# Two layers: causal attention with routed FFN, then chunked recurrent update

A Trainium2 kernel in raw Bass, and a series of changes to it. Each change is traced through the code, then its result is given.

The kernel processes `SEQS` sequences of 512 tokens in a software pipeline: in one iteration `run` prepares the next sequence (projections, row maxima, expert gates), does the attention of the current one and the second layer of the previous one. Each engine has its own program but walks `run` in the same order of five steps with ten units each. In attention `s_unit` forms scores whose row maxima over the causal keys enter `qst` from row `MAXROW` on, `e_unit` forms masked scores minus maxima in the two banks of `ps_e`, the scalar engine writes their `Exp` to `prob`, and `pv` multiplies with `vaug`. All order between engines comes from semaphores that count up over the whole kernel: `Seq.count(per, k)` gives the threshold for sequence c as c * per + k, and `after` skips thresholds that nothing has to reach. `ss_ready` and `rn_ready` each carry one extra increment from the preparation of the centroids.

## The kernel

This version passes the check below. Parts that the changes do not touch are left out, as marked.

~~~python
from contextlib import ExitStack
import concourse.bass as bass
from concourse import mybir
ALU = mybir.AluOpType
ACT = mybir.ActivationFunctionType
F32 = mybir.dt.float32
BF16 = mybir.dt.bfloat16
AX_X = mybir.AxisListType.X
P = 128
HEADS, HD = 16, 8
EXPERTS, HID = 8, 64
DS = 64
LR = 0.01
LN_EPS = 1e-5
NORM_EPS = 1e-12
NEG = -1e30
PARTS = 3
PAIRS = PARTS * PARTS * HD
MAXROW = 96
GROUPS, GH = 4, 4
UNITS = 10
LEVELS = 7
A_FILLS = 16
A_XNT, A_Q, A_K, A_LOGIT, A_GT, A_H, A_GB, A_OUT, A_V, A_MT = 0, 1, 2, 3, 4, 5, 9, 13, 14, 15
# ... lines 25 to 27 left out
def c0_a(k):
    return 4 + 2 * (k - 1)
def c0_d(k):
    return 5 + 2 * (k - 1)
def c1_dt(k):
    return 4 + (k - 1)
def c0_r(c):
    return 17 + 3 * (c - 1)
def c0_u(c):
    return 15 if c == 0 else 18 + 3 * (c - 1)
def c0_s(c):
    return 16 if c == 0 else 19 + 3 * (c - 1)
PLAN = {
# ... lines 41 to 51 left out
}
PLAN_NEXT = ("ln1_stats", "ln1_norm", "xnt", "q", "k", "v", "logits", "gates", "gt", "h0", "h1", "h2", "h3", "gelu",
             "gb0", "gb1", "gb2", "gb3", "out", "m_rows")
PLAN_CURRENT = ("pv0", "pv1", "pv2", "yt", "x1")
class Seq:
    def __init__(self, pair, c):
        self.pair, self.c, self.parity = pair, c, c % 2
    def count(self, per, k):
        if self.pair is None:
            return self.c * per + k
        return self.pair * (2 * per) + (self.c * per + k)
    def index(self):
        return self.c if self.pair is None else self.pair * 2 + self.c
def after(eng, sem, value):
    if not (isinstance(value, int) and value <= 0):
        eng.wait_ge(sem, value)
def two_layers(nc, x_in, W_dq, W_uq, W_dkv, W_uk, W_uv, W_o, w1_in, b1_in, w2_in, b2_in, cent_in, route_in,
               Wk_in, bk_in, Wv_in, bv_in, Wq_in, bq_in, gamma_in, beta_in, sign_in, out):
    SEQS, TOK, D = x_in.shape
    NT = TOK // P
    QL = W_dq.shape[0]
    KVL = W_dkv.shape[0]
    NC = EXPERTS * HID // P
    assert D == P and NT == 4 and SEQS % 2 == 0 and NC == 4
    with ExitStack() as ctx:
        def sb(name, shape, dt=F32):
            return ctx.enter_context(nc.sbuf_tensor(name, shape, dt))
        def psum(name, shape, dt=F32):
            return ctx.enter_context(nc.psum_tensor(name, shape, dt))
        def sem(name):
            return ctx.enter_context(nc.semaphore(name))
# ... lines 83 to 189 left out
        max_scratch = nc.dram_tensor("max_scratch", (PARTS * 32, TOK), BF16).ap()
        scratch = nc.dram_tensor("split_scratch", (2, PARTS, P, TOK), BF16).ap()
        names = """const_ready mask_step loaded prep_pe prep_out prep_out2 prep_sign stack_zeroed
        x_loaded scratch_written stack_loaded mscratch_written mrow_loaded stored
        a_filled a_emptied c0_filled c0_emptied c1_filled c1_emptied pv_used yt_filled v_emptied
        s_filled s_emptied e_filled e_emptied
        stats0 stats1 stats2 mv0 mv1 mv2 var0 var1 var2 rstd0 rstd1 rstd2 norm0 norm1 norm2
        ss_ready ssm_ready rn_ready hi_ready mid_ready parts_ready
        cos_ready top_ready keep_ready dlt_ready ex_ready gm_ready gsum_ready grec_ready gate_ready
        ghi_ready grest_ready gmid_ready gparts_ready gelu_ready tg_ready
        nm_ready mhi_ready mrest_ready mmid_ready mparts_ready
        rden_ready attg_ready x1_ready
        dtmp_ready inv1_ready pair_ready tf_ready syg_ready out_ready""".split()
        S = {n: sem(n) for n in names}
        block = ctx.enter_context(nc.Block())
        fences = [0]
        def settled(eng, sem, value):
            eng.wait_ge(sem, value)
            if not isinstance(value, int):
                fences[0] += 1
                spot = fence[0:1, fences[0]:fences[0] + 1]
                eng.tensor_tensor(spot, ident[0:1, 0:1], ident[0:1, 0:1], ALU.mult)
        def bcast(ap, axis, n):
            ap = ap.unsqueeze(axis)
            shape = list(ap.shape)
            shape[axis] = n
            return ap.to_broadcast(shape)
        def run(eng, pieces, unit):
            def iteration(nxt, cur, prev):
                if "start" in pieces and nxt is not None:
                    pieces["start"](nxt)
                for step in range(GROUPS + 1):
                    for u in range(UNITS):
                        unit(cur if step < GROUPS else None, step, nxt if step > 0 else None, step - 1, u)
                        for name in PLAN.get((step, u), []):
                            of = nxt if name in PLAN_NEXT else cur if name in PLAN_CURRENT else prev
                            if of is not None and name in pieces:
                                if name in ("pv0", "pv1"):
                                    pieces[name](of, step if u >= 5 else step - 1)
                                elif name in ("pv2", "yt"):
                                    pieces[name](of, step - 1)
                                else:
                                    pieces[name](of)
            def last(prev):
                for step in range(GROUPS + 1):
                    for u in range(UNITS):
                        for name in PLAN.get((step, u), []):
                            if name not in PLAN_NEXT + PLAN_CURRENT and name in pieces:
                                pieces[name](prev)
            def first(nxt):
                iteration(nxt, None, None)
            first(Seq(None, 0))
            iteration(Seq(None, 1), Seq(None, 0), None)
            with eng.Fori(0, (SEQS - 2) // 2) as pair:
                for odd in range(2):
                    iteration(Seq(pair, 2 + odd), Seq(pair, 1 + odd), Seq(pair, odd))
            iteration(None, Seq(None, SEQS - 1), Seq(None, SEQS - 2))
            last(Seq(None, SEQS - 1))
        x_view = x_in.rearrange("b (i p) d -> b p i d", p=P)
        out_view = out.rearrange("b (i p) d -> b p i d", p=P)
        def row(v):
            return v.rearrange("(o d) -> o d", o=1)
# ... lines 252 to 262 left out
        LOADED = 16 * (len(loads) + len(zero_loads))
        @block.sync
        def _(sp):
            for dst, src in loads:
                sp.dma_start(dst, src).then_inc(S["loaded"], 16)
            sp.wait_ge(S["stack_zeroed"], 1)
            for dst, src in zero_loads:
                sp.dma_start(dst, src).then_inc(S["loaded"], 16)
            def start(b):
                after(sp, S["x1_ready"], b.count(1, -1))
                sp.dma_start(x_sb[b.parity][:, :, :], x_view[b.index()] if b.pair is None else
                             x_view[bass.ds(b.index(), 1)].rearrange("o p i d -> (o p) i d")).then_inc(S["x_loaded"], 16)
            def k(b):
                for n in range(2):
                    after(sp, S["stack_loaded"], b.count(192, 0))
                    sp.wait_ge(S["parts_ready"], b.count(2, n + 1))
                    sp.dma_start(scratch[n].rearrange("r s q -> s r q"), parts[n][:, :, :]).then_inc(S["scratch_written"], 16)
                after(sp, S["e_filled"], b.count(GROUPS * UNITS, -GROUPS * UNITS))
                sp.wait_ge(S["scratch_written"], b.count(32, 32))
                q_rows = scratch[0].rearrange("r (d h) q -> (r d) (h q)", d=HD)
                k_rows = scratch[1].rearrange("r (d h) q -> (r d) (h q)", d=HD)
                n3 = PARTS * HD
                for s in range(PARTS):
                    sp.dma_start(qst[b.parity][n3 * s:n3 * s + n3, :, :].rearrange("p h q -> p (h q)"), q_rows,
                                 max_dma_last_dim=4096).then_inc(S["stack_loaded"], 16)
                    for r in range(PARTS):
                        lo = n3 * s + HD * r
                        sp.dma_start(kst[b.parity][lo:lo + HD, :, :].rearrange("p h q -> p (h q)"), k_rows[HD * s:HD * s + HD, :],
                                     max_dma_last_dim=4096).then_inc(S["stack_loaded"], 16)
            def m_rows(b):
                sp.wait_ge(S["a_emptied"], b.count(A_FILLS, A_MT + 1))
                sp.dma_start(max_scratch, mrow[:, :]).then_inc(S["mscratch_written"], 16)
                sp.wait_ge(S["mscratch_written"], b.count(16, 16))
                sp.dma_start(qst[b.parity][MAXROW:MAXROW + PARTS, :, :].rearrange("r h q -> r (h q)"),
                             max_scratch.rearrange("(r h) q -> r h q", r=PARTS)[:, 0:HEADS, :].rearrange("r h q -> r (h q)"), max_dma_last_dim=2048).then_inc(S["mrow_loaded"], 16)
            def c_out(b):
                sp.wait_ge(S["out_ready"], b.count(1, 1))
                sp.dma_start(out_view[b.index()] if b.pair is None else
                             out_view[bass.ds(b.index(), 1)].rearrange("o p i d -> (o p) i d"), out_sb[:, :, :]).then_inc(S["stored"], 16)
            run(sp, {"start": start, "k": k, "m_rows": m_rows, "c_out": c_out}, lambda *a: None)
            sp.wait_ge(S["stored"], 16 * SEQS)
        @block.gpsimd
        def _(pool):
            g = nc.gpsimd
            steps = [0]
            def chain(ins):
                steps[0] += 1
                ins.then_inc(S["mask_step"], 1)
                pool.wait_ge(S["mask_step"], steps[0])
            chain(g.memset(b2f[:, :], 0.0))
            chain(g.memset(vecs[:, :], 0.0))
            chain(g.memset(vkrow[:, :], 0.0))
            for p in range(2):
                chain(g.memset(qst[p][64:P, :, :], 0.0))
                chain(g.memset(kst[p][64:P, :, :], 0.0))
                chain(g.memset(kst[p][MAXROW:MAXROW + PARTS, :, :], 1.0))
            g.memset(halfpow[:, :], -0.5).then_inc(S["stack_zeroed"], 1)
            chain(g.memset(ident[:, :], 0.0))
            chain(g.affine_select(out=ident[:, :], in_=ident[:, :], compare_op=ALU.not_equal, fill=1.0, base=0,
                                  pattern=[[-1, P]], channel_multiplier=1))
            chain(g.tensor_copy(identb[:, :], ident[:, :]))
            chain(g.memset(ones_row[:, :], 1.0))
            g.memset(state[:, :], 0.0).then_inc(S["const_ready"], 1)
            chain(g.memset(vaug[:, :, :, :], 0.0))
            chain(g.memset(vaug[:, :, :, HD:HD + 1], 1.0))
# ... lines 328 to 348 left out
            for lv in range(LEVELS):
# ... lines 350 to 355 left out
                chain(g.affine_select(out=half, in_=half, compare_op=ALU.is_ge, fill=0.0, base=s - 1,
                                      pattern=[[2 * s, nb], [0, s]], channel_multiplier=-1))
            g.memset(wkT[:, DS:P], 0.0).then_inc(S["const_ready"], 1)
            g.memset(wqT[:, DS:P], 0.0).then_inc(S["const_ready"], 1)
            g.memset(wvk[:, P + DS:2 * P], 0.0).then_inc(S["const_ready"], 1)
            pool.wait_ge(S["ss_ready"], 1)
            chain(g.tensor_scalar(cent_rn[:, 0:1], cent_ss[:, :], NORM_EPS * NORM_EPS, None, ALU.max))
            g.tensor_tensor(cent_rn[:, 1:2], cent_rn[:, 0:1], halfpow[0:EXPERTS, 0:1], ALU.pow).then_inc(S["rn_ready"], 1)
            def ln_rstd(n, b):
                settled(pool, S[f"mv{n}"], b.count(NT, NT))
                g.tensor_scalar(vare[n][:, :], mv[n][:, :, 1], LN_EPS, None, ALU.add).then_inc(S[f"var{n}"], 1)
                pool.wait_ge(S[f"var{n}"], b.count(1, 1))
                g.tensor_tensor(rstd[n][:, :], vare[n][:, :], halfpow[:, :], ALU.pow).then_inc(S[f"rstd{n}"], 1)
            def split_rest(n, b):
                settled(pool, S["a_emptied"], b.count(A_FILLS, A_Q + n + 1))
                g.tensor_copy(parts[n][:, 1, :], rest[n]).then_inc(S["mid_ready"], 1)
                pool.wait_ge(S["mid_ready"], b.count(2, n + 1))
                g.tensor_tensor(parts[n][:, 2, :], rest[n], parts[n][:, 1, :], ALU.subtract).then_inc(S["parts_ready"], 1)
            def token_norms(b):
                settled(pool, S["ss_ready"], b.count(NT, NT + 1))
                g.tensor_scalar(ssm[:, :], ss[:, :], NORM_EPS * NORM_EPS, None, ALU.max).then_inc(S["ssm_ready"], 1)
                pool.wait_ge(S["ssm_ready"], b.count(1, 1))
                g.tensor_tensor(rn[:, :], ssm[:, :], halfpow[:, :], ALU.pow).then_inc(S["rn_ready"], 1)
            def gates(b):
                settled(pool, S["gate_ready"], b.count(1, 1))
                g.tensor_copy(gparts[:, :, 0, :], gate[:, :, :]).then_inc(S["ghi_ready"], 1)
                pool.wait_ge(S["ghi_ready"], b.count(1, 1))
                g.tensor_tensor(grest[:, :, :], gate[:, :, :], gparts[:, :, 0, :], ALU.subtract).then_inc(S["grest_ready"], 1)
                settled(pool, S["grest_ready"], b.count(1, 1))
                g.tensor_copy(gparts[:, :, 1, :], grest[:, :, :]).then_inc(S["gmid_ready"], 1)
                pool.wait_ge(S["gmid_ready"], b.count(1, 1))
                g.tensor_tensor(gparts[:, :, 2, :], grest[:, :, :], gparts[:, :, 1, :], ALU.subtract).then_inc(S["gparts_ready"], 1)
            def m_rows(b):
                settled(pool, S["nm_ready"], b.count(1, 1))
                g.tensor_copy(mparts[:, :, 0, 0:HEADS], nm[:, :, :]).then_inc(S["mhi_ready"], 1)
                pool.wait_ge(S["mhi_ready"], b.count(1, 1))
                g.tensor_tensor(nmrest[:, :, :], nm[:, :, :], mparts[:, :, 0, 0:HEADS], ALU.subtract).then_inc(S["mrest_ready"], 1)
                settled(pool, S["mrest_ready"], b.count(1, 1))
                g.tensor_copy(mparts[:, :, 1, 0:HEADS], nmrest[:, :, :]).then_inc(S["mmid_ready"], 1)
                pool.wait_ge(S["mmid_ready"], b.count(1, 1))
                g.tensor_tensor(mparts[:, :, 2, 0:HEADS], nmrest[:, :, :], mparts[:, :, 1, 0:HEADS], ALU.subtract).then_inc(S["mparts_ready"], 1)
            def x1_piece(b):
                p = b.parity
                pool.wait_ge(S["v_emptied"], b.count(2 * GROUPS, 2 * GROUPS))
                g.tensor_tensor(att[:, :, :], att[:, :, :], gate_out[p][:, :, :], ALU.mult).then_inc(S["attg_ready"], 1)
                pool.wait_ge(S["attg_ready"], b.count(1, 1))
                after(pool, S["out_ready"], b.count(1, -1))
                g.tensor_tensor(x1[p][:, :, :], x_sb[p][:, :, :], att[:, :, :], ALU.add).then_inc(S["x1_ready"], 1)
            def c_gram(b):
                eye = bcast(ident[:, :], 1, NT)
                pool.wait_ge(S["c0_emptied"], b.count(C0_FILLS, C0_GRAM + 1))
                for n, (mask, dst) in enumerate(((lowmask0[:, :], inv[1]), (upmask[:, 0, :], invT[1]))):
                    g.tensor_tensor((sy, syg)[n][:, :, :], gram[:, :, :], bcast(mask, 1, NT), ALU.mult).then_inc(S["dtmp_ready"], 1)
                    pool.wait_ge(S["dtmp_ready"], b.count(2, n + 1))
                    g.tensor_tensor(dst[:, :, :], eye, (sy, syg)[n][:, :, :], ALU.subtract).then_inc(S["inv1_ready"], 1)
                pairs(b, 1)
                pairs(b, 2)
            def pairs(b, lv):
                if lv < LEVELS:
                    if lv > 2:
                        pool.wait_ge(S["c0_filled"], b.count(C0_FILLS, c0_a(lv - 2) + 1))
                    g.tensor_tensor(pair_up[lv % 2][:, :, :], gram[:, :, :], bcast(upmask[:, lv, :], 1, NT), ALU.mult)\
                        .then_inc(S["pair_ready"], 1)
            def c_out(b):
                pool.wait_ge(S["c1_emptied"], b.count(C1_FILLS, C1_Y + 1))
                g.tensor_tensor(syg[:, :, :], sy[:, :, :], tF[:, :].rearrange("p (i d) -> p i d", i=NT), ALU.mult)\
                    .then_inc(S["syg_ready"], 1)
                pool.wait_ge(S["syg_ready"], b.count(1, 1))
                after(pool, S["stored"], b.count(16, 0))
                g.tensor_tensor(out_sb[:, :, :], x1[b.parity][:, :, :], syg[:, :, :], ALU.add).then_inc(S["out_ready"], 1)
            levels = {f"lev_d{lv}": lambda b, lv=lv: pairs(b, lv + 2) for lv in range(1, LEVELS)}
            run(pool, levels | {"ln1_norm": lambda b: ln_rstd(0, b), "ln2_norm": lambda b: ln_rstd(1, b), "ln3_norm": lambda b: ln_rstd(2, b),
                       "q": lambda b: split_rest(0, b), "k": lambda b: split_rest(1, b), "xnt": token_norms, "gates": gates,
                       "m_rows": m_rows, "x1": x1_piece, "c_gram": c_gram, "c_out": c_out}, lambda *a: None)
        @block.tensor
        def _(pe):
            mm, tr = nc.tensor.matmul, nc.tensor.transpose
            pe.wait_ge(S["const_ready"], 1)
            pe.wait_ge(S["loaded"], LOADED)
            done = [0]
            def prep(ins, need=None):
                done[0] += 1
                ins.then_inc(S["prep_pe"], 1)
            def ready(n):
                pe.wait_ge(S["prep_out"], n)
            prep(tr(ps_a[0:QL, 0:P], nat["uq"][:, :], ident[:, :]))
            prep(tr(ps_c0[:, 0:P], nat["o"][:, :], ident[:, :]))
# ... lines 443 to 460 left out
            ready(PREP_OUT)
            pe.wait_ge(S["const_ready"], 4)
            def a_fill(b, n):
                after(pe, S["a_emptied"], b.count(A_FILLS, n))
            def c0_fill(b, n):
                after(pe, S["c0_emptied"], b.count(C0_FILLS, n))
            def c1_fill(b, n):
                after(pe, S["c1_emptied"], b.count(C1_FILLS, n))
            def tok(i):
                return slice(i * P, (i + 1) * P)
            def xnt(b):
                a_fill(b, A_XNT)
                pe.wait_ge(S["norm0"], b.count(NT, NT))
                for i in range(NT):
                    last = tr(ps_a[:, tok(i)], xn[:, i, :], ident[:, :])
                last.then_inc(S["a_filled"], 1)
            def qk(b, n):
                a_fill(b, A_Q + n)
                mm(ps_a[:, :], (w_q, w_k)[n][:, :], xnT[:, :], start=True, stop=True).then_inc(S["a_filled"], 1)
# ... lines 480 to 484 left out
            def logits(b):
                a_fill(b, A_LOGIT)
                for i in range(NT):
                    last = mm(ps_a[:, 16 * i:16 * i + 16], xnT[:, tok(i)], rwT[:, :], start=True, stop=True)
                last.then_inc(S["a_filled"], 1)
# ... lines 490 to 496 left out
            def h(b, c):
                a_fill(b, A_H + c)
                mm(ps_a[:, :], w1s[:, 2 * c:2 * c + 2, :].rearrange("p e f -> p (e f)"), xnT[:, :], start=True, stop=True)\
                    .then_inc(S["a_filled"], 1)
            def gb(b, c):
                a_fill(b, A_GB + c)
                mm(ps_a[:, :], pick[:, c, :], gT[:, :], start=True, stop=True).then_inc(S["a_filled"], 1)
            def out_piece(b):
# ... lines 505 to 512 left out
                last.then_inc(S["a_filled"], 1)
            def m_rows(b):
                a_fill(b, A_MT)
                pe.wait_ge(S["mparts_ready"], b.count(1, 1))
                for i in range(NT):
                    last = tr(ps_a[:, :].bitcast(BF16)[0:PARTS * 32, tok(i)],
                              mparts[:, i, :, :].rearrange("p r h -> p (r h)"), identb[:, :])
                last.then_inc(S["a_filled"], 1)
            def unit(cur, grp, nxt, mgrp, u):
                if cur is not None:
                    e_unit(cur, grp, u)
                if nxt is not None:
                    s_unit(nxt, mgrp, u)
            def e_unit(b, grp, u):
                q, k = qst[b.parity], kst[b.parity]
                bank = u % 2
                after(pe, S["e_emptied"], b.count(GROUPS * UNITS, UNITS * grp + u - 1))
                if grp == 0 and u == 0:
                    pe.wait_ge(S["stack_loaded"], b.count(192, 192))
                    pe.wait_ge(S["mrow_loaded"], b.count(16, 16))
                todo = [(u, 0, 0)] if u < 4 else [(u - 4, 1, 0), (u - 4, 3, 384)] if u < 8 else \
                    [(2 * (u - 8), 2, 0), (2 * (u - 8) + 1, 2, 256)]
                if u < 4:
                    diag = ps_e[:, bank, 0:P].rearrange("p (a c) -> p a c", a=1)
                else:
                    step = 384 if u < 8 else 256
                    diag = ps_e[:, bank, :].rearrange("p (a c) -> p a c", c=P)[:, 0:step // P + 1:step // P, :]
                mm(diag, negmask[:, :], bcast(identb[:, :], 1, len(todo)), start=True, stop=False, skip_group_check=True)
                for hh, j, at in todo:
                    hd = GH * grp + hh
                    last = mm(ps_e[:, bank, at:at + TOK - P * j], k[:, hd, tok(j)], q[:, hd, P * j:TOK],
                              start=False, stop=True, skip_group_check=True)
                last.then_inc(S["e_filled"], 1)
            def s_unit(b, grp, u):
                q, k = qst[b.parity], kst[b.parity]
                bank = u % 2
                after(pe, S["s_emptied"], b.count(GROUPS * UNITS, UNITS * grp + u - 1))
                if grp == 0 and u == 0:
                    pe.wait_ge(S["stack_loaded"], b.count(192, 192))
                diag = u < NT
                if diag:
                    mm(ps_s[:, bank, :].rearrange("p (a c) -> p a c", a=GH), identb[:, :], bcast(negmask[:, :], 1, GH),
                       start=True, stop=False, skip_group_check=True)
                i, keys, hds = S_UNIT[u]
                for n, hh in enumerate(hds):
                    w = keys[1] - keys[0]
                    hd = GH * grp + hh
                    last = mm(ps_s[:, bank, w * n:w * (n + 1)], q[0:MAXROW, hd, tok(i)], k[0:MAXROW, hd, keys[0]:keys[1]],
                              start=(n == 0 and not diag), stop=True, skip_group_check=True)
                last.then_inc(S["s_filled"], 1)
            def pv(b, grp, piece):
                if piece == 0:
                    after(pe, S["v_emptied"], b.count(2 * GROUPS, 2 * grp))
                    if grp == 0:
                        pe.wait_ge(S["a_emptied"], b.count(A_FILLS, A_V + 1))
                pe.wait_ge(S["e_emptied"], b.count(GROUPS * UNITS, UNITS * grp + (4, 8, 10)[piece]))
                for j, u0, at in (((0, 0, 0),), ((1, 4, 0), (3, 4, 384)), ((2, 8, 0),))[piece]:
                    for hh in range(GH):
                        u, o = (u0 + hh, at) if j != 2 else (u0 + hh // 2, 256 * (hh % 2))
                        last = mm(ps_v[32 * hh:32 * hh + 32, P * j:TOK], vaug[:, j, GH * grp + hh, :],
                                  prob[:, u, o:o + TOK - P * j], start=(j == 0), stop=(j == 2), skip_group_check=True)
                last.then_inc(S["pv_used"], 1)
            def yt(b, grp):
                pe.wait_ge(S["v_emptied"], b.count(2 * GROUPS, 2 * grp + 1))
                for i in range(NT):
                    last = tr(ps_v[:, tok(i)], yT[:, tok(i)], ident[:, :])
                last.then_inc(S["yt_filled"], 1)
            def c_xn2t(b):
                c0_fill(b, C0_XN2T)
                pe.wait_ge(S["norm1"], b.count(NT, NT))
                for i in range(NT):
                    last = tr(ps_c0[:, tok(i)], xn2[:, i, :], ident[:, :])
                last.then_inc(S["c0_filled"], 1)
            def c_ht(b):
                c1_fill(b, C1_HT)
                pe.wait_ge(S["norm2"], b.count(NT, NT))
                for i in range(NT):
                    last = tr(ps_c1[:, tok(i)], hn[:, i, :], ident[:, :])
                last.then_inc(S["c1_filled"], 1)
            def c_kt(b):
                c0_fill(b, C0_KT)
                pe.wait_ge(S["c1_emptied"], b.count(C1_FILLS, C1_HT + 1))
                mm(ps_c0[:, :], wkT[:, :], hT[:, :], start=True, stop=True).then_inc(S["c0_filled"], 1)
            def c_qt(b):
                c1_fill(b, C1_QT)
                mm(ps_c1[:, :], wqT[:, :], hT[:, :], start=True, stop=True).then_inc(S["c1_filled"], 1)
# ... lines 599 to 622 left out
            def lev_d(b, lv):
                c1_fill(b, c1_dt(lv))
                pe.wait_ge(S["c0_emptied"], b.count(C0_FILLS, c0_a(lv) + 1))
                for i in range(NT):
                    last = mm(ps_c1[:, tok(i)], ablk[:, i, :], invT[lv % 2][:, i, :], start=True, stop=True)
                last.then_inc(S["c1_filled"], 1)
                if lv < LEVELS - 1:
                    c0_fill(b, c0_d(lv))
                    for i in range(NT):
                        last = mm(ps_c0[:, tok(i)], invT[lv % 2][:, i, :], ablk[:, i, :], start=True, stop=True)
                    last.then_inc(S["c0_filled"], 1)
# ... lines 634 to 638 left out
            def c_r(b, c):
                c0_fill(b, c0_r(c))
                mm(ps_c0[:, 0:P], kT[:, tok(c)], state[:, :], start=True, stop=True).then_inc(S["c0_filled"], 1)
            def c_u(b, c):
                c0_fill(b, c0_u(c))
                if c == 0:
                    pe.wait_ge(S["c1_emptied"], b.count(C1_FILLS, c1_dt(LEVELS - 1) + 1))
                mm(ps_c0[:, 0:P], invT[LEVELS % 2][:, c, :], vk[:, 0, 0:P] if c == 0 else rhs[:, :], start=True, stop=True)\
                    .then_inc(S["c0_filled"], 1)
            def c_y(b, c):
                if c == 0:
                    c1_fill(b, C1_Y)
                pe.wait_ge(S["c0_emptied"], b.count(C0_FILLS, c0_u(c) + 1))
                if c > 0:
                    mm(ps_c1[:, tok(c)], qT[:, tok(c)], state[:, :], start=False, stop=False, skip_group_check=True)
# ... lines 654 to 668 left out
                pieces[f"c_r{c}"] = lambda b, c=c: c_r(b, c)
                pieces[f"c_u{c}"] = lambda b, c=c: c_u(b, c)
                pieces[f"c_y{c}"] = lambda b, c=c: c_y(b, c)
            run(pe, pieces, unit)
        @block.scalar
        def _(act):
            af = nc.scalar.activation
            copy = nc.scalar.copy
            sqrt_hd = float(HD) ** 0.5
            act.wait_ge(S["loaded"], LOADED)
            af(cent_sq[:, :], nat["cent"][:, :], ACT.Square, accum_out=cent_ss[:, :]).then_inc(S["ss_ready"], 1)
            def prep(n, dst, src, scale=None):
                act.wait_ge(S["prep_pe"], n)
                (copy(dst, src) if scale is None else nc.scalar.mul(dst, src, scale)).then_inc(S["prep_out"], 1)
            perm = lambda w: w.rearrange("c (h d) -> c d h", d=HD)
            perm_out = lambda w: w.rearrange("c (d h) -> c d h", d=HD)
            prep(1, uqT[:, :], ps_a[0:QL, 0:P])
            prep(2, oT[:, :], ps_c0[:, 0:P])
            prep(3, wqeT[:, :], ps_c1[:, 0:P])
# ... lines 688 to 695 left out
            prep(11, vecT[:, :], ps_v[:, 0:NC + 4])
            act.wait_ge(S["prep_out"], 12)
            nc.scalar.mul(bq_lr[:, :], vecT[:, NC + 3:NC + 4], LR).then_inc(S["prep_out"], 1)
            prep(12, wvk[:, 0:P], ps_a[:, 0:P])
            act.wait_ge(S["prep_pe"], 13)
            af(sgT[:, :], ps_c0[:, 0:P], ACT.Sign).then_inc(S["prep_sign"], 1)
            act.wait_ge(S["prep_sign"], 1)
            nc.scalar.mul(sgT[:, :], sgT[:, :], 0.5).then_inc(S["prep_out"], 1)
            prep(14, vkbias[:, :], ps_c1[:, 0:2 * P])
            act.wait_ge(S["rn_ready"], 1)
            nc.scalar.mul(rw[0:EXPERTS, :], nat["cent"][:, :], cent_rn[:, 1:2]).then_inc(S["prep_out"], 1)
            prep(15, rwT[:, :], ps_a[:, 0:2 * EXPERTS])
            def a_full(b, n):
                act.wait_ge(S["a_filled"], b.count(A_FILLS, n + 1))
            def c0_full(b, n):
                act.wait_ge(S["c0_filled"], b.count(C0_FILLS, n + 1))
            def c1_full(b, n):
                act.wait_ge(S["c1_filled"], b.count(C1_FILLS, n + 1))
            def xnt(b):
                act.wait_ge(S["norm0"], b.count(NT, NT))
                after(act, S["rn_ready"], b.count(1, 1))
                for i in range(NT):
                    af(tG[:, i * P:(i + 1) * P], xn[:, i, :], ACT.Square, accum_out=ss[:, i:i + 1]).then_inc(S["ss_ready"], 1)
                a_full(b, A_XNT)
                copy(xnT[:, :], ps_a[:, :]).then_inc(S["a_emptied"], 1)
            def split_hi(b, n):
                a_full(b, A_Q + n)
                after(act, S["scratch_written"], b.count(32, 0))
                copy(parts[n][:, 0, :], ps_a[:, :]).then_inc(S["hi_ready"], 1)
            def v(b):
# ... lines 726 to 729 left out
            def gates(b):
                act.wait_ge(S["dlt_ready"], b.count(1, 1))
                af(ex[:, :, :], dlt[:, :, :], ACT.Exp).then_inc(S["ex_ready"], 1)
            def gt(b):
                a_full(b, A_GT)
                copy(gT[0:PARTS * EXPERTS, :], ps_a[:, :].bitcast(BF16)[0:PARTS * EXPERTS, 0:TOK]).then_inc(S["a_emptied"], 1)
            def h(b, c):
                a_full(b, A_H + c)
                after(act, S["gelu_ready"], b.count(1, 0))
                af(hid[:, c, :], ps_a[:, :], ACT.Identity, bias=vecT[:, c:c + 1]).then_inc(S["a_emptied"], 1)
            def gelu(b):
                act.wait_ge(S["a_emptied"], b.count(A_FILLS, A_H + NC))
                af(hid[:, :, :], hid[:, :, :], ACT.Gelu).then_inc(S["gelu_ready"], 1)
            def out_piece(b):
                a_full(b, A_OUT)
                af(tG[:, :], ps_a[:, :], ACT.Tanh).then_inc(S["tg_ready"], 1)
            def m_rows(b):
                a_full(b, A_MT)
                after(act, S["mscratch_written"], b.count(16, 0))
                copy(mrow[:, :], ps_a[:, :].bitcast(BF16)[0:PARTS * 32, 0:TOK]).then_inc(S["a_emptied"], 1)
            def unit(cur, grp, nxt, mgrp, u):
                if cur is None:
                    return
                act.wait_ge(S["e_filled"], cur.count(GROUPS * UNITS, UNITS * grp + u + 1))
                if u in (0, 4, 8):
                    after(act, S["pv_used"], cur.count(3 * GROUPS, 3 * (grp - 1) + u // 4 + 1))
                af(prob[:, u, :], ps_e[:, u % 2, :], ACT.Exp).then_inc(S["e_emptied"], 1)
            def pv(b, grp):
                act.wait_ge(S["pv_used"], b.count(3 * GROUPS, 3 * grp + 3))
                copy(yT[:, :], ps_v[:, :]).then_inc(S["v_emptied"], 1)
            def c_xn2t(b):
                c0_full(b, C0_XN2T)
                copy(xn2T[:, :], ps_c0[:, :]).then_inc(S["c0_emptied"], 1)
            def c_ht(b):
                c1_full(b, C1_HT)
                af(hT[:, :], ps_c1[:, :], ACT.Identity, bias=vecT[:, NC + 1:NC + 2], scale=vecT[:, NC:NC + 1]).then_inc(S["c1_emptied"], 1)
            def c_kt(b):
                c0_full(b, C0_KT)
                af(kT[:, :], ps_c0[:, :], ACT.Identity, bias=vecT[:, NC + 2:NC + 3]).then_inc(S["c0_emptied"], 1)
            def c_qt(b):
                c1_full(b, C1_QT)
                af(qT[:, :], ps_c1[:, :], ACT.Identity, bias=bq_lr[:, :], scale=LR).then_inc(S["c1_emptied"], 1)
            def c_gram(b):
                c0_full(b, C0_GRAM)
                copy(gram[:, :, :].rearrange("p i d -> p (i d)"), ps_c0[:, :]).then_inc(S["c0_emptied"], 1)
            def lev_a(b, lv):
                c0_full(b, c0_a(lv))
                copy(ablk[:, :, :].rearrange("p i d -> p (i d)"), ps_c0[:, :]).then_inc(S["c0_emptied"], 1)
            def c_ffn(b):
                c1_full(b, C1_FFN)
                after(act, S["syg_ready"], b.count(1, 0))
                af(tF[:, :], ps_c1[:, :], ACT.Tanh).then_inc(S["tf_ready"], 1)
            def c_u(b, c):
                c0_full(b, c0_u(c))
                copy(u_sb[:, :], ps_c0[:, 0:P]).then_inc(S["c0_emptied"], 1)
# ... lines 785 to 794 left out
        def _(dve):
# ... lines 796 to 801 left out
            dve.wait_ge(S["prep_out2"], 3)
            vec.tensor_tensor(b2r[:, 1, :], b2r[:, 0, :], b2p[:, 0, :], ALU.subtract).then_inc(S["prep_out2"], 1)
            dve.wait_ge(S["prep_out2"], 4)
            vec.tensor_copy(b2p[:, 1, :], b2r[:, 1, :]).then_inc(S["prep_out2"], 1)
            dve.wait_ge(S["prep_out2"], 5)
            vec.tensor_tensor(b2p[:, 2, :], b2r[:, 1, :], b2p[:, 1, :], ALU.subtract).then_inc(S["prep_out2"], 1)
            dve.wait_ge(S["const_ready"], 4)
            dve.wait_ge(S["prep_out"], PREP_OUT)
            def a_full(b, n):
                dve.wait_ge(S["a_filled"], b.count(A_FILLS, n + 1))
            def c0_full(b, n):
                dve.wait_ge(S["c0_filled"], b.count(C0_FILLS, n + 1))
            def c1_full(b, n):
                dve.wait_ge(S["c1_filled"], b.count(C1_FILLS, n + 1))
            def ln_stats(n, b):
# ... lines 817 to 819 left out
                elif n == 1:
                    dve.wait_ge(S["x1_ready"], b.count(1, 1))
                    src = x1[b.parity]
                else:
# ... lines 824 to 826 left out
                    vec.bn_stats(stats[n][:, i, :], src[:, i, :]).then_inc(S[f"stats{n}"], 1)
                settled(dve, S[f"stats{n}"], b.count(NT, NT))
                for i in range(NT):
                    vec.bn_aggr(mv[n][:, i, :], stats[n][:, i, :]).then_inc(S[f"mv{n}"], 1)
            def ln_norm(n, b):
                src, dst = ((x_sb[b.parity], xn), (x1[b.parity], xn2), (xn2, hn))[n]
                dve.wait_ge(S[f"rstd{n}"], b.count(1, 1))
                if n == 0:
                    after(dve, S["a_filled"], b.count(A_FILLS, -A_FILLS + A_XNT + 1))
                    after(dve, S["ss_ready"], b.count(NT, 1))
                elif n == 1:
                    after(dve, S["c1_emptied"], b.count(C1_FILLS, 0))
                else:
                    after(dve, S["c1_filled"], b.count(C1_FILLS, 0))
                for i in range(NT):
                    vec.tensor_scalar(dst[:, i, :], src[:, i, :], mv[n][:, i, 0:1], rstd[n][:, i:i + 1], ALU.subtract, ALU.mult)\
                        .then_inc(S[f"norm{n}"], 1)
            def split_rest(b, n):
                dve.wait_ge(S["hi_ready"], b.count(2, n + 1))
                after(dve, S["parts_ready"], b.count(2, 0))
                vec.tensor_tensor(rest[n], ps_a[:, :], parts[n][:, 0, :], ALU.subtract).then_inc(S["a_emptied"], 1)
            def logits(b):
                a_full(b, A_LOGIT)
                dve.wait_ge(S["rn_ready"], b.count(1, 2))
                lg = ps_a[:, 0:2 * EXPERTS * NT].rearrange("p (i e) -> p i e", i=NT)
                vec.tensor_tensor(coss[:, :, :], lg[:, :, 0:EXPERTS], bcast(rn[:, :], 2, EXPERTS), ALU.mult).then_inc(S["cos_ready"], 1)
                dve.wait_ge(S["cos_ready"], b.count(1, 1))
                vec.tensor_tensor(logit[:, :, :], lg[:, :, EXPERTS:2 * EXPERTS], coss[:, :, :], ALU.add).then_inc(S["a_emptied"], 1)
                settled(dve, S["a_emptied"], b.count(A_FILLS, A_LOGIT + 1))
                for i in range(NT):
                    vec.max(top8[:, i, :], logit[:, i, :]).then_inc(S["top_ready"], 1)
            def gates(b):
                dve.wait_ge(S["top_ready"], b.count(NT, NT))
# ... lines 860 to 870 left out
                dve.wait_ge(S["grec_ready"], b.count(1, 1))
                vec.tensor_tensor(gate[:, :, :], gm[:, :, :], bcast(grec[:, :], 2, EXPERTS), ALU.mult).then_inc(S["gate_ready"], 1)
            def gb(b, c):
                a_full(b, A_GB + c)
                dve.wait_ge(S["gelu_ready"], b.count(1, 1))
                vec.tensor_tensor(hid[:, c, :], hid[:, c, :], ps_a[:, :], ALU.mult).then_inc(S["a_emptied"], 1)
            def out_piece(b):
                dve.wait_ge(S["tg_ready"], b.count(1, 1))
                after(dve, S["attg_ready"], b.count(1, -1))
                vec.scalar_tensor_tensor(out=gate_out[b.parity][:, :, :].rearrange("p i d -> p (i d)"), in0=tG[:, :], scalar=1.0,
                                         in1=ps_a[:, :], op0=ALU.add, op1=ALU.mult).then_inc(S["a_emptied"], 1)
            def unit(cur, grp, nxt, mgrp, u):
                if nxt is None:
                    return
                i, keys, hds = S_UNIT[u]
                if mgrp == 0 and u == 0:
                    after(dve, S["nm_ready"], nxt.count(1, 0))
                dve.wait_ge(S["s_filled"], nxt.count(GROUPS * UNITS, UNITS * mgrp + u + 1))
                h0 = GH * mgrp + hds[0]
                vec.tensor_reduce(cand[:, i, h0:h0 + len(hds), S_SLOT[u]],
                                  ps_s[:, u % 2, :].rearrange("p (a c) -> p a c", a=len(hds)), AX_X, ALU.max)\
                    .then_inc(S["s_emptied"], 1)
# ... lines 893 to 917 left out
            def lev_d(b, lv):
                old, new = lv % 2, (lv + 1) % 2
                flat = lambda t: t[:, :, :].rearrange("p i d -> p (i d)")
                if lv == 1:
                    dve.wait_ge(S["inv1_ready"], b.count(2, 2))
                c1_full(b, c1_dt(lv))
                vec.tensor_tensor(flat(invT[new]), flat(invT[old]), ps_c1[:, :], ALU.subtract).then_inc(S["c1_emptied"], 1)
                if lv < LEVELS - 1:
                    c0_full(b, c0_d(lv))
                    vec.tensor_tensor(flat(inv[new]), flat(inv[old]), ps_c0[:, :], ALU.subtract).then_inc(S["c0_emptied"], 1)
# ... lines 928 to 950 left out
                      "q": lambda b: split_rest(b, 0), "k": lambda b: split_rest(b, 1), "logits": logits, "gates": gates,
                      "out": out_piece, "m_rows": m_rows, "yt": yt, "c_vk": c_vk, "c_gram": c_gram, "c_ffn": c_ffn}
            for c in range(NC):
                pieces[f"gb{c}"] = lambda b, c=c: gb(b, c)
                pieces[f"c_r{c}"] = lambda b, c=c: c_r(b, c)
                pieces[f"c_y{c}"] = lambda b, c=c: c_y(b, c)
            for lv in range(1, LEVELS):
                pieces[f"lev_d{lv}"] = lambda b, lv=lv: lev_d(b, lv)
            run(dve, pieces, unit)
PREP_OUT = 18
S_UNIT = [(i, (P * i, P * i + P), (0, 1, 2, 3)) for i in range(4)] + [
    (1, (0, 128), (0, 1, 2, 3)), (2, (0, 256), (0, 1)), (2, (0, 256), (2, 3)),
    (3, (0, 256), (0, 1)), (3, (0, 256), (2, 3)), (3, (256, 384), (0, 1, 2, 3))]
S_SLOT = [0, 0, 0, 0, 1, 1, 1, 1, 1, 2]
_INS = ["L0_attn_x", "L0_attn_W_dq", "L0_attn_W_uq", "L0_attn_W_dkv", "L0_attn_W_uk", "L0_attn_W_uv", "L0_attn_W_o",
        "L0_ffn_w1", "L0_ffn_b1", "L0_ffn_w2", "L0_ffn_b2", "L0_ffn_centroids", "L0_ffn_w_route",
        "L1_attn_Wk", "L1_attn_bk", "L1_attn_Wv", "L1_attn_bv", "L1_attn_Wq", "L1_attn_bq", "L1_attn_gamma", "L1_attn_beta",
        "L1_ffn_weight"]
def kernel(**inputs):
# ... lines 970 to 975 left out
    for name in _INS:
        a = _np.ascontiguousarray(inputs[name])
        arrays[f"in_{name}_dram"] = a
        args.append(nc.dram_tensor(f"in_{name}_dram", a.shape, _mybir.dt.from_np(a.dtype), kind="ExternalInput").ap())
    shape = tuple(inputs["L0_attn_x"].shape)
    args.append(nc.dram_tensor("out_dram", shape, _mybir.dt.float32, kind="ExternalOutput").ap())
# ... lines 982 to 986 left out
~~~

## The check

Each version is built for the chip and then run in the instruction-level simulator with its race detector on. The run must end, and the outputs must be finite and agree with the reference within bounds. A version can fail by a data race (a PSUM bank conflict among them), a semaphore race, a deadlock, NaN or inf, wrong values, a read of memory that it has not written, or a refusal by the build. The simulator fills memory that was never written with NaN and refuses most reads of bytes that still belong to an earlier tile.

## Change 1, to the kernel above

~~~diff
--- before.py
+++ after.py
@@ -198,7 +198,7 @@
         cos_ready top_ready keep_ready dlt_ready ex_ready gm_ready gsum_ready grec_ready gate_ready
         ghi_ready grest_ready gmid_ready gparts_ready gelu_ready tg_ready
         nm_ready mhi_ready mrest_ready mmid_ready mparts_ready
-        rden_ready attg_ready x1_ready
+        diag_masked rden_ready attg_ready x1_ready
         dtmp_ready inv1_ready pair_ready tf_ready syg_ready out_ready""".split()
         S = {n: sem(n) for n in names}
         block = ctx.enter_context(nc.Block())
@@ -423,10 +423,20 @@
                 pool.wait_ge(S["syg_ready"], b.count(1, 1))
                 after(pool, S["stored"], b.count(16, 0))
                 g.tensor_tensor(out_sb[:, :, :], x1[b.parity][:, :, :], syg[:, :, :], ALU.add).then_inc(S["out_ready"], 1)
+            def unit(cur, grp, nxt, mgrp, u):
+                if cur is None:
+                    return
+                pr = prob
+                todo = {3: [(0, pr[:, 0:4, 0:P])], 7: [(1, pr[:, 4:8, 0:P]), (2, pr[:, 4:8, 384:512])],
+                        9: [(3, pr[:, 8:10, :].rearrange("p a (b c) -> p (a b) c", b=2)[:, :, 0:P])]}
+                for n, blk in todo.get(u, []):
+                    settled(pool, S["e_emptied"], cur.count(GROUPS * UNITS, UNITS * grp + u + 1))
+                    g.affine_select(out=blk, in_=blk, compare_op=ALU.is_ge, fill=0.0, base=0,
+                                    pattern=[[0, GH], [1, P]], channel_multiplier=-1).then_inc(S["diag_masked"], 1)
             levels = {f"lev_d{lv}": lambda b, lv=lv: pairs(b, lv + 2) for lv in range(1, LEVELS)}
             run(pool, levels | {"ln1_norm": lambda b: ln_rstd(0, b), "ln2_norm": lambda b: ln_rstd(1, b), "ln3_norm": lambda b: ln_rstd(2, b),
                        "q": lambda b: split_rest(0, b), "k": lambda b: split_rest(1, b), "xnt": token_norms, "gates": gates,
-                       "m_rows": m_rows, "x1": x1_piece, "c_gram": c_gram, "c_out": c_out}, lambda *a: None)
+                       "m_rows": m_rows, "x1": x1_piece, "c_gram": c_gram, "c_out": c_out}, unit)
         @block.tensor
         def _(pe):
             mm, tr = nc.tensor.matmul, nc.tensor.transpose
@@ -532,16 +542,10 @@
                     pe.wait_ge(S["mrow_loaded"], b.count(16, 16))
                 todo = [(u, 0, 0)] if u < 4 else [(u - 4, 1, 0), (u - 4, 3, 384)] if u < 8 else \
                     [(2 * (u - 8), 2, 0), (2 * (u - 8) + 1, 2, 256)]
-                if u < 4:
-                    diag = ps_e[:, bank, 0:P].rearrange("p (a c) -> p a c", a=1)
-                else:
-                    step = 384 if u < 8 else 256
-                    diag = ps_e[:, bank, :].rearrange("p (a c) -> p a c", c=P)[:, 0:step // P + 1:step // P, :]
-                mm(diag, negmask[:, :], bcast(identb[:, :], 1, len(todo)), start=True, stop=False, skip_group_check=True)
-                for hh, j, at in todo:
+                for n, (hh, j, at) in enumerate(todo):
                     hd = GH * grp + hh
                     last = mm(ps_e[:, bank, at:at + TOK - P * j], k[:, hd, tok(j)], q[:, hd, P * j:TOK],
-                              start=False, stop=True, skip_group_check=True)
+                              start=(n == 0), stop=True, skip_group_check=True)
                 last.then_inc(S["e_filled"], 1)
             def s_unit(b, grp, u):
                 q, k = qst[b.parity], kst[b.parity]
@@ -565,8 +569,8 @@
                     after(pe, S["v_emptied"], b.count(2 * GROUPS, 2 * grp))
                     if grp == 0:
                         pe.wait_ge(S["a_emptied"], b.count(A_FILLS, A_V + 1))
-                pe.wait_ge(S["e_emptied"], b.count(GROUPS * UNITS, UNITS * grp + (4, 8, 10)[piece]))
-                for j, u0, at in (((0, 0, 0),), ((1, 4, 0), (3, 4, 384)), ((2, 8, 0),))[piece]:
+                for j, mask, u0, at in (((0, 0, 0, 0),), ((1, 1, 4, 0), (3, 2, 4, 384)), ((2, 3, 8, 0),))[piece]:
+                    pe.wait_ge(S["diag_masked"], b.count(4 * GROUPS, 4 * grp + mask + 1))
                     for hh in range(GH):
                         u, o = (u0 + hh, at) if j != 2 else (u0 + hh // 2, 256 * (hh % 2))
                         last = mm(ps_v[32 * hh:32 * hh + 32, P * j:TOK], vaug[:, j, GH * grp + hh, :],
~~~

The causal masking of `ps_e` moves from the `negmask` matmul in `e_unit` to a GpSimd `affine_select` on `prob`, counted by the new semaphore `diag_masked`. Two things are to be checked: whether `affine_select` zeroes exactly the entries `negmask` suppressed, whatever `Exp` left there, and whether `start=(n == 0)` makes every matmul of a `ps_e` bank overwrite stale data.

In a diagonal block of `prob` the partition is the key and the column the query. `pattern=[[0, GH], [1, P]]` with `channel_multiplier=-1` keeps column >= partition and fills the rest, the keys after the query. The views at u = 3, 7 and 9 name the blocks of j = 0, then 1 and 3, then 2. These are the entries that `negmask` covered.

For `u >= 4` the first matmul has `start=True`. The Trainium skill, "PSUM — Partial Sum Buffer", states that this clears the written bits of the whole bank, so the second matmul overwrites its columns. No stale data stays.

Between the two stands `af(prob[:, u, :], ps_e[:, u % 2, :], ACT.Exp)`. The row maxima are taken only over keys not after the query; for query 0 that is one key. A later key's score minus that maximum has no upper bound, and above about 88.7 its exponential exceeds fp32. For such a score `Exp` of `ps_e` yields infinity before any select runs. The select stores `fill=0.0` over it, so `pv` would not read it; the check's finiteness rule is broken.

Verdict: it produces NaN or inf.

Result: the version produced NaN or inf.

~~~text
NonfiniteError: dt.float32@ps_e_set:[[1024, 128], [1, 512]]_acted has 1 nonfinite elements, 0.00152587890625%
~~~

## Change 2, to the kernel above

~~~diff
--- before.py
+++ after.py
@@ -58,12 +58,12 @@
         self.pair, self.c, self.parity = pair, c, c % 2
     def count(self, per, k):
         if self.pair is None:
-            return self.c * per + k
-        return self.pair * (2 * per) + (self.c * per + k)
+            return self.c * per + k + 1
+        return self.pair * (2 * per) + (self.c * per + k + 1)
     def index(self):
         return self.c if self.pair is None else self.pair * 2 + self.c
 def after(eng, sem, value):
-    if not (isinstance(value, int) and value <= 0):
+    if not (isinstance(value, int) and value <= 1):
         eng.wait_ge(sem, value)
 def two_layers(nc, x_in, W_dq, W_uq, W_dkv, W_uk, W_uv, W_o, w1_in, b1_in, w2_in, b2_in, cent_in, route_in,
                Wk_in, bk_in, Wv_in, bv_in, Wq_in, bq_in, gamma_in, beta_in, sign_in, out):
@@ -300,7 +300,7 @@
                 sp.dma_start(out_view[b.index()] if b.pair is None else
                              out_view[bass.ds(b.index(), 1)].rearrange("o p i d -> (o p) i d"), out_sb[:, :, :]).then_inc(S["stored"], 16)
             run(sp, {"start": start, "k": k, "m_rows": m_rows, "c_out": c_out}, lambda *a: None)
-            sp.wait_ge(S["stored"], 16 * SEQS)
+            sp.wait_ge(S["stored"], 16 * SEQS + 1)
         @block.gpsimd
         def _(pool):
             g = nc.gpsimd
@@ -372,7 +372,7 @@
                 pool.wait_ge(S["mid_ready"], b.count(2, n + 1))
                 g.tensor_tensor(parts[n][:, 2, :], rest[n], parts[n][:, 1, :], ALU.subtract).then_inc(S["parts_ready"], 1)
             def token_norms(b):
-                settled(pool, S["ss_ready"], b.count(NT, NT + 1))
+                settled(pool, S["ss_ready"], b.count(NT, NT))
                 g.tensor_scalar(ssm[:, :], ss[:, :], NORM_EPS * NORM_EPS, None, ALU.max).then_inc(S["ssm_ready"], 1)
                 pool.wait_ge(S["ssm_ready"], b.count(1, 1))
                 g.tensor_tensor(rn[:, :], ssm[:, :], halfpow[:, :], ALU.pow).then_inc(S["rn_ready"], 1)
@@ -675,6 +675,9 @@
             af = nc.scalar.activation
             copy = nc.scalar.copy
             sqrt_hd = float(HD) ** 0.5
+            for n in names:
+                if n not in ONCE:
+                    act.sem_inc(S[n], 1)
             act.wait_ge(S["loaded"], LOADED)
             af(cent_sq[:, :], nat["cent"][:, :], ACT.Square, accum_out=cent_ss[:, :]).then_inc(S["ss_ready"], 1)
             def prep(n, dst, src, scale=None):
@@ -713,7 +716,7 @@
                 act.wait_ge(S["c1_filled"], b.count(C1_FILLS, n + 1))
             def xnt(b):
                 act.wait_ge(S["norm0"], b.count(NT, NT))
-                after(act, S["rn_ready"], b.count(1, 1))
+                after(act, S["rn_ready"], b.count(1, 0))
                 for i in range(NT):
                     af(tG[:, i * P:(i + 1) * P], xn[:, i, :], ACT.Square, accum_out=ss[:, i:i + 1]).then_inc(S["ss_ready"], 1)
                 a_full(b, A_XNT)
@@ -833,7 +836,7 @@
                 dve.wait_ge(S[f"rstd{n}"], b.count(1, 1))
                 if n == 0:
                     after(dve, S["a_filled"], b.count(A_FILLS, -A_FILLS + A_XNT + 1))
-                    after(dve, S["ss_ready"], b.count(NT, 1))
+                    after(dve, S["ss_ready"], b.count(NT, 0))
                 elif n == 1:
                     after(dve, S["c1_emptied"], b.count(C1_FILLS, 0))
                 else:
@@ -847,7 +850,7 @@
                 vec.tensor_tensor(rest[n], ps_a[:, :], parts[n][:, 0, :], ALU.subtract).then_inc(S["a_emptied"], 1)
             def logits(b):
                 a_full(b, A_LOGIT)
-                dve.wait_ge(S["rn_ready"], b.count(1, 2))
+                dve.wait_ge(S["rn_ready"], b.count(1, 1))
                 lg = ps_a[:, 0:2 * EXPERTS * NT].rearrange("p (i e) -> p i e", i=NT)
                 vec.tensor_tensor(coss[:, :, :], lg[:, :, 0:EXPERTS], bcast(rn[:, :], 2, EXPERTS), ALU.mult).then_inc(S["cos_ready"], 1)
                 dve.wait_ge(S["cos_ready"], b.count(1, 1))
@@ -957,6 +960,8 @@
             for lv in range(1, LEVELS):
                 pieces[f"lev_d{lv}"] = lambda b, lv=lv: lev_d(b, lv)
             run(dve, pieces, unit)
+ONCE = ("const_ready", "mask_step", "loaded", "prep_pe", "prep_out", "prep_out2", "prep_sign", "stack_zeroed",
+        "ss_ready", "rn_ready")
 PREP_OUT = 18
 S_UNIT = [(i, (P * i, P * i + P), (0, 1, 2, 3)) for i in range(4)] + [
     (1, (0, 128), (0, 1, 2, 3)), (2, (0, 256), (0, 1)), (2, (0, 256), (2, 3)),
~~~

Every semaphore outside `ONCE` is raised by one at the start of the scalar engine's program, and the thresholds from `count`, `after` and the final `stored` wait move up by one. Two things are to be checked: whether the rewritten `ss_ready` and `rn_ready` waits match the single increment each gets in preparation, and whether `after` with `value <= 1` skips only waits with nothing to order.

`ss_ready` takes one increment from the `cent_ss` activation and `NT` per sequence; `rn_ready` takes one from `cent_rn` and one per sequence. Both stand in `ONCE`, so `sem_inc` skips them and the `+ 1` in `count` stands for the preparation increment. `token_norms` still waits for 4c + 5, `logits` for c + 2, `xnt` for c + 1 and `ln_norm` for 4c + 1. For a semaphore with `sem_inc`, c * per + k + 1 still needs c * per + k producer increments, and `stored` ends at exactly `16 * SEQS + 1`.

`after` now drops integer values up to 1, which means c * per + k <= 0. On the raised semaphores that is the same set as before. Two waits are newly dropped, both for c = 0. In `xnt` the scalar engine has already passed `act.wait_ge(S["rn_ready"], 1)` in its preparation. In `ln_norm` the wait protects `xn` from the preceding sequence's `Square` reads, and sequence 0 has no predecessor. Inside the loop the values are expressions and are always waited for.

Verdict: it passes the check.

Result: the version passed the check.

## Change 3, to the kernel above

~~~diff
--- before.py
+++ after.py
@@ -198,7 +198,7 @@
         cos_ready top_ready keep_ready dlt_ready ex_ready gm_ready gsum_ready grec_ready gate_ready
         ghi_ready grest_ready gmid_ready gparts_ready gelu_ready tg_ready
         nm_ready mhi_ready mrest_ready mmid_ready mparts_ready
-        rden_ready attg_ready x1_ready
+        diag_masked rden_ready attg_ready x1_ready
         dtmp_ready inv1_ready pair_ready tf_ready syg_ready out_ready""".split()
         S = {n: sem(n) for n in names}
         block = ctx.enter_context(nc.Block())
@@ -423,10 +423,20 @@
                 pool.wait_ge(S["syg_ready"], b.count(1, 1))
                 after(pool, S["stored"], b.count(16, 0))
                 g.tensor_tensor(out_sb[:, :, :], x1[b.parity][:, :, :], syg[:, :, :], ALU.add).then_inc(S["out_ready"], 1)
+            def unit(cur, grp, nxt, mgrp, u):
+                if cur is None:
+                    return
+                pr = prob
+                todo = {3: [(0, pr[:, 0:4, 0:P])], 7: [(1, pr[:, 4:8, 0:P]), (2, pr[:, 4:8, 384:512])],
+                        9: [(3, pr[:, 8:10, :].rearrange("p a (b c) -> p (a b) c", b=2)[:, :, 0:P])]}
+                for n, blk in todo.get(u, []):
+                    settled(pool, S["e_emptied"], cur.count(GROUPS * UNITS, UNITS * grp + u + 1))
+                    g.affine_select(out=blk, in_=blk, compare_op=ALU.is_ge, fill=0.0, base=0,
+                                    pattern=[[0, GH], [1, P]], channel_multiplier=-1).then_inc(S["diag_masked"], 1)
             levels = {f"lev_d{lv}": lambda b, lv=lv: pairs(b, lv + 2) for lv in range(1, LEVELS)}
             run(pool, levels | {"ln1_norm": lambda b: ln_rstd(0, b), "ln2_norm": lambda b: ln_rstd(1, b), "ln3_norm": lambda b: ln_rstd(2, b),
                        "q": lambda b: split_rest(0, b), "k": lambda b: split_rest(1, b), "xnt": token_norms, "gates": gates,
-                       "m_rows": m_rows, "x1": x1_piece, "c_gram": c_gram, "c_out": c_out}, lambda *a: None)
+                       "m_rows": m_rows, "x1": x1_piece, "c_gram": c_gram, "c_out": c_out}, unit)
         @block.tensor
         def _(pe):
             mm, tr = nc.tensor.matmul, nc.tensor.transpose
@@ -565,8 +575,8 @@
                     after(pe, S["v_emptied"], b.count(2 * GROUPS, 2 * grp))
                     if grp == 0:
                         pe.wait_ge(S["a_emptied"], b.count(A_FILLS, A_V + 1))
-                pe.wait_ge(S["e_emptied"], b.count(GROUPS * UNITS, UNITS * grp + (4, 8, 10)[piece]))
-                for j, u0, at in (((0, 0, 0),), ((1, 4, 0), (3, 4, 384)), ((2, 8, 0),))[piece]:
+                for j, mask, u0, at in (((0, 0, 0, 0),), ((1, 1, 4, 0), (3, 2, 4, 384)), ((2, 3, 8, 0),))[piece]:
+                    pe.wait_ge(S["diag_masked"], b.count(4 * GROUPS, 4 * grp + mask + 1))
                     for hh in range(GH):
                         u, o = (u0 + hh, at) if j != 2 else (u0 + hh // 2, 256 * (hh % 2))
                         last = mm(ps_v[32 * hh:32 * hh + 32, P * j:TOK], vaug[:, j, GH * grp + hh, :],
~~~

A GpSimd `affine_select` on the diagonal blocks of `prob` is added, counted by `diag_masked`, and `pv` waits on that semaphore instead of `e_emptied`, while the `negmask` matmul stays. Two things are to be checked: whether each `diag_masked` threshold in `pv` covers the `prob` slices its matmuls read, and whether GpSimd's new `e_emptied` waits form no cycle with its other pieces.

GpSimd issues four selects per group, 16 per sequence, which matches `4 * GROUPS`. Select 0 waits for `e_emptied` at `UNITS * grp` + 4, selects 1 and 2 at + 8, select 3 at + 10. `pv` waits for `4 * grp` + 1 before j = 0 (units 0 to 3), + 2 and + 3 before j = 1 and 3 (units 4 to 7), + 4 before j = 2 (units 8 and 9). Each select's own wait covers every `Exp` of those units, so the threshold covers both writers. The filled entries are already 0 through `NEG`. `Exp` rewrites a slot only after `pv_used`, raised behind these waits.

All engines walk `run` in one (step, u) order, with `unit` ahead of the pieces. A select needs `Exp` of its own unit, which needs `e_unit` there and `pv_used` of the preceding group, hence only selects that GpSimd issued earlier. `token_norms`, `split_rest`, `gates`, `m_rows` and `c_gram` wait on pieces under the same key in `run`; `ln_rstd` waits on the statistics ahead of it and `pairs` on the `lev_a` ahead of it. `x1_piece` needs `yt` of group 3, which falls in step 4, past the last select. These chains lead backwards.

Verdict: it passes the check.

Result: the version passed the check.

## Change 4, on top of change 2

~~~diff
--- before.py
+++ after.py
@@ -58,12 +58,12 @@
         self.pair, self.c, self.parity = pair, c, c % 2
     def count(self, per, k):
         if self.pair is None:
-            return self.c * per + k + 1
-        return self.pair * (2 * per) + (self.c * per + k + 1)
+            return self.c * per + k
+        return self.pair * (2 * per) + (self.c * per + k)
     def index(self):
         return self.c if self.pair is None else self.pair * 2 + self.c
 def after(eng, sem, value):
-    if not (isinstance(value, int) and value <= 1):
+    if not (isinstance(value, int) and value <= 0):
         eng.wait_ge(sem, value)
 def two_layers(nc, x_in, W_dq, W_uq, W_dkv, W_uk, W_uv, W_o, w1_in, b1_in, w2_in, b2_in, cent_in, route_in,
                Wk_in, bk_in, Wv_in, bv_in, Wq_in, bq_in, gamma_in, beta_in, sign_in, out):
@@ -836,7 +836,7 @@
                 dve.wait_ge(S[f"rstd{n}"], b.count(1, 1))
                 if n == 0:
                     after(dve, S["a_filled"], b.count(A_FILLS, -A_FILLS + A_XNT + 1))
-                    after(dve, S["ss_ready"], b.count(NT, 0))
+                    after(dve, S["ss_ready"], b.count(NT, 1))
                 elif n == 1:
                     after(dve, S["c1_emptied"], b.count(C1_FILLS, 0))
                 else:
~~~

`Seq.count`, `after` and the `ss_ready` wait in `ln_norm` return to their earlier values, while the scalar engine's `sem_inc` loop and the other edited waits stay. Two things are to be checked: whether the `count` thresholds still cover the producer's last increment on semaphores raised by `sem_inc`, and whether the waits in `token_norms` and `logits` still allow for the preparation increments of `ss_ready` and `rn_ready`.

The scalar engine's first instructions raise every semaphore outside `ONCE` by one, `parts_ready` among them. `count` no longer adds one. In the sync engine's `k` for sequence 0 and n = 0, `after` skips `stack_loaded` at 0, and `sp.wait_ge(S["parts_ready"], b.count(2, n + 1))` asks for 1. The intended increment is the last subtract of `split_rest`; the `sem_inc` alone now satisfies it. The next line starts a DMA from `parts[n]`, the query parts.

The sync engine reaches this after issuing the weight loads, waiting for `stack_zeroed` and issuing the load of `start(b)`. The writer of `parts[0][:, 0, :]`, the copy in `split_hi`, stands behind `LOADED`, the whole preparation and `xnt`. The DMA so reads query parts in which nothing has been written.

The second place is short as well. For sequence 0 `token_norms` waits for 4, which is the preparation increment and three `Square` activations, and `logits` waits for 1, which `cent_rn` alone supplies. Both lie behind the preparation, so the DMA in `k` is met first.

Verdict: it reads memory that it has not written, or goes out of bounds.

Result: the version read memory that it had not written, or went out of bounds.

~~~text
RuntimeError: Attempt to read data for sbuf tensor qparts (id: 82) accessed memory that's uninitialized
~~~

## Change 5, to the kernel above

~~~diff
--- before.py
+++ after.py
@@ -847,7 +847,7 @@
                 vec.tensor_tensor(rest[n], ps_a[:, :], parts[n][:, 0, :], ALU.subtract).then_inc(S["a_emptied"], 1)
             def logits(b):
                 a_full(b, A_LOGIT)
-                dve.wait_ge(S["rn_ready"], b.count(1, 2))
+                dve.wait_ge(S["rn_ready"], b.count(1, 1))
                 lg = ps_a[:, 0:2 * EXPERTS * NT].rearrange("p (i e) -> p i e", i=NT)
                 vec.tensor_tensor(coss[:, :, :], lg[:, :, 0:EXPERTS], bcast(rn[:, :], 2, EXPERTS), ALU.mult).then_inc(S["cos_ready"], 1)
                 dve.wait_ge(S["cos_ready"], b.count(1, 1))
~~~

The threshold of the `rn_ready` wait in the vector engine's `logits` goes from `b.count(1, 2)` to `b.count(1, 1)`. Two things are to be checked: whether the new threshold, given the increment `rn_ready` takes from the `cent_rn` computation, stands for the current sequence's `token_norms`, and whether GpSimd's write of `rn` is ordered before the multiply into `coss` reads it.

`rn_ready` is raised once in preparation, by the `ALU.pow` into `cent_rn[:, 1:2]`, and once per sequence, by the `ALU.pow` into `rn` in `token_norms`. When the `rn` of sequence c is complete the count is c + 2. The new threshold is c + 1: the preparation increment and the c earlier sequences. For sequence 0 it is 1, which `cent_rn` meets before `token_norms` has written anything.

The multiply into `coss` reads `bcast(rn[:, :], 2, EXPERTS)`. Its other wait, `a_full(b, A_LOGIT)`, follows the logits matmuls, and those wait for three emptied fills of `ps_a`: the scalar engine's copy to `xnT` and the vector engine's two `split_rest`. Those rest on `a_filled` and `hi_ready`, not on `token_norms`. The `rstd0` wait in `ln_norm` does tie the vector engine to GpSimd, but `ln_rstd` runs ahead of `token_norms`, whose `Square` inputs need `norm0`. For sequence 0 no wait so orders GpSimd's write of `rn` before this read, and the two race.

Verdict: it fails with a data race.

Result: the version failed with a data race.

~~~text
RaceCondition: Single-core race (core 0)
READ(rn) without proper synchronization with prior op WRITE(rn) which is Pool instruction #67, but this READ is only synchronized with Pool instructions through #65.
Prior Instruction I-431 :  PL TensorTensor wait:S[ssm_ready]>=1 out=[dt.float32@rn_set:[[4, 128], [1, 4]]] in=[dt.float32@ssm_set:[[4, 128], [1, 4]], dt.float32@halfpow_set:[[4, 128], [1, 4]]] op=AluOpType.pow  update:S[rn_ready]++1
Current Instruction I-6658 : DVE TensorTensor wait:S[rn_ready]>=1 out=[dt.float32@coss_set:[[32, 128], [1, 32]]] in=[dt.float32@ps_a_set:[[512, 128], [16, 4], [1, 8]], dt.float32@rn_set:[[4, 128], [1, 4], [0, 8]]] op=AluOpType.mult  update:S[cos_ready]++1
~~~

## Change 6, on top of change 3

~~~diff
--- before.py
+++ after.py
@@ -198,7 +198,7 @@
         cos_ready top_ready keep_ready dlt_ready ex_ready gm_ready gsum_ready grec_ready gate_ready
         ghi_ready grest_ready gmid_ready gparts_ready gelu_ready tg_ready
         nm_ready mhi_ready mrest_ready mmid_ready mparts_ready
-        diag_masked rden_ready attg_ready x1_ready
+        rden_ready attg_ready x1_ready
         dtmp_ready inv1_ready pair_ready tf_ready syg_ready out_ready""".split()
         S = {n: sem(n) for n in names}
         block = ctx.enter_context(nc.Block())
@@ -436,7 +436,7 @@
             levels = {f"lev_d{lv}": lambda b, lv=lv: pairs(b, lv + 2) for lv in range(1, LEVELS)}
             run(pool, levels | {"ln1_norm": lambda b: ln_rstd(0, b), "ln2_norm": lambda b: ln_rstd(1, b), "ln3_norm": lambda b: ln_rstd(2, b),
                        "q": lambda b: split_rest(0, b), "k": lambda b: split_rest(1, b), "xnt": token_norms, "gates": gates,
-                       "m_rows": m_rows, "x1": x1_piece, "c_gram": c_gram, "c_out": c_out}, unit)
+                       "m_rows": m_rows, "x1": x1_piece, "c_gram": c_gram, "c_out": c_out}, lambda *a: None)
         @block.tensor
         def _(pe):
             mm, tr = nc.tensor.matmul, nc.tensor.transpose
@@ -575,8 +575,8 @@
                     after(pe, S["v_emptied"], b.count(2 * GROUPS, 2 * grp))
                     if grp == 0:
                         pe.wait_ge(S["a_emptied"], b.count(A_FILLS, A_V + 1))
-                for j, mask, u0, at in (((0, 0, 0, 0),), ((1, 1, 4, 0), (3, 2, 4, 384)), ((2, 3, 8, 0),))[piece]:
-                    pe.wait_ge(S["diag_masked"], b.count(4 * GROUPS, 4 * grp + mask + 1))
+                pe.wait_ge(S["e_emptied"], b.count(GROUPS * UNITS, UNITS * grp + (4, 8, 10)[piece]))
+                for j, u0, at in (((0, 0, 0),), ((1, 4, 0), (3, 4, 384)), ((2, 8, 0),))[piece]:
                     for hh in range(GH):
                         u, o = (u0 + hh, at) if j != 2 else (u0 + hh // 2, 256 * (hh % 2))
                         last = mm(ps_v[32 * hh:32 * hh + 32, P * j:TOK], vaug[:, j, GH * grp + hh, :],
~~~

The `diag_masked` semaphore is removed, GpSimd's `unit` is no longer passed to `run`, and `pv` waits on `e_emptied` again. Two things are to be checked: whether no code that is still executed looks up `S["diag_masked"]`, and whether the `e_emptied` thresholds `(4, 8, 10)` cover every `prob` slice, already masked through `negmask`, that each piece of `pv` reads.

`S` is built from `names`, which no longer holds `diag_masked`, so a lookup would fail when the program is built. In the printed code the name remains once, inside the body of GpSimd's `unit`. That body runs only if it is called, and GpSimd now passes `lambda *a: None` to `run`. The tensor, scalar and vector programs define functions called `unit` of their own, and `pv` no longer names the semaphore. No lookup takes place.

`Exp` raises `e_emptied` once per unit, ten per group. Piece 0 of `pv` reads units 0 to 3 and waits for 4, piece 1 reads units 4 to 7 and waits for 8, piece 2 reads units 8 and 9 and waits for 10. The values are masked before `Exp`: `e_unit` first writes `negmask` with `start=True` on columns 0:128, plus 384:512 for units 4 to 7 or 256:384 for units 8 and 9. The score matmuls with `start=False` add there and, as the Trainium skill, "PSUM — Partial Sum Buffer", states, overwrite where the bit is clear. `Exp` of about -1e30 is 0.

Verdict: it passes the check.

Result: the version passed the check.

## Change 7, on top of change 2

~~~diff
--- before.py
+++ after.py
@@ -300,7 +300,7 @@
                 sp.dma_start(out_view[b.index()] if b.pair is None else
                              out_view[bass.ds(b.index(), 1)].rearrange("o p i d -> (o p) i d"), out_sb[:, :, :]).then_inc(S["stored"], 16)
             run(sp, {"start": start, "k": k, "m_rows": m_rows, "c_out": c_out}, lambda *a: None)
-            sp.wait_ge(S["stored"], 16 * SEQS + 1)
+            sp.wait_ge(S["stored"], 16 * SEQS)
         @block.gpsimd
         def _(pool):
             g = nc.gpsimd
~~~

The sync engine's last wait on `stored` goes from `16 * SEQS + 1` to `16 * SEQS`, while `stored` still receives one `sem_inc` from the scalar engine. Two things are to be checked: whether `stored` can reach `16 * SEQS` only once the last output DMA has fully landed, and whether the `stored` waits in GpSimd's `c_out` still protect `out_sb` until each store has read it.

`stored` receives one `sem_inc` from the scalar engine and 16 from each of `SEQS` output DMAs, so it ends at `16 * SEQS + 1`. Once the sequences before the last are stored it stands at 16 * (SEQS - 1) + 1. The last store needs 15 further increments to bring it to `16 * SEQS`. The Trainium skill, "DMA: Bandwidth & Descriptors", states that the increments of one DMA come from up to 16 engines that finish independently, and that only the full 16 means that all data landed. The final wait can therefore pass with one increment of the last store outstanding, and the count does not tell which bytes are still on their way.

In `c_out` GpSimd's `after(pool, S["stored"], b.count(16, 0))` asks for 16c + 1. Store c starts only after `out_ready`, which GpSimd raises behind this wait, so the value needs the `sem_inc` and all c earlier stores in full. `out_sb` stays protected. The fault is the sync engine's closing wait alone: it can be met part-way through the final store, and the program may end before that output is complete.

Verdict: it fails with a semaphore race.

Result: the version failed with a semaphore race.

~~~text
SemaphoreRace: SP (I-8637) waits for semaphore $113 stored >= 128, which can be met part-way through SP (I-299) (incremented it to 129): on hardware the wait may pass before all of it has landed.
~~~

## Change 8, on top of change 2

~~~diff
--- before.py
+++ after.py
@@ -63,7 +63,7 @@
     def index(self):
         return self.c if self.pair is None else self.pair * 2 + self.c
 def after(eng, sem, value):
-    if not (isinstance(value, int) and value <= 1):
+    if not (isinstance(value, int) and value <= 0):
         eng.wait_ge(sem, value)
 def two_layers(nc, x_in, W_dq, W_uq, W_dkv, W_uk, W_uv, W_o, w1_in, b1_in, w2_in, b2_in, cent_in, route_in,
                Wk_in, bk_in, Wv_in, bv_in, Wq_in, bq_in, gamma_in, beta_in, sign_in, out):
~~~

The bound in `after` goes from `value <= 1` to `value <= 0`, so waits with a threshold of one are now issued. Two things are to be checked: whether every semaphore so waited on reaches one, through the scalar engine's `sem_inc` or the preparation increments of `ss_ready` and `rn_ready`, without depending on the waiter, and whether the added waits leave the order of increments on each semaphore unambiguous.

The waits now added are those with c * per + k = 0, for example `a_fill(b, A_XNT)` at c = 0, `e_emptied` at group 0 and u = 1, or `x1_ready` in `start` at c = 1. Outside `ONCE` each of these semaphores gets its 1 from the `act.sem_inc` loop, which stands ahead of the scalar engine's first wait and depends on nobody. `ss_ready` gets it from the `cent_ss` activation, behind `LOADED` only. `rn_ready` gets it from GpSimd's `cent_rn`, behind `ss_ready`, and the scalar engine has waited for that in its preparation. No waiter stands in its own chain.

Thresholds and increments stay as they were; waits only add order. In the printed lines the DMA semaphores waited for at 1 are `stack_loaded`, `scratch_written`, `mscratch_written` and `stored`. Their DMAs follow `parts_ready`, `a_emptied` or `out_ready`, which rest on scalar-engine work behind the `sem_inc` loop. So the first 1 on each is the `sem_inc`, never a part of a DMA. The closing wait still asks for the full `16 * SEQS + 1`.

Verdict: it passes the check.

Result: the version passed the check.
